# A change to a kernel

A Trainium2 kernel in raw Bass. Each change is traced through the code before it is run; then its result is given, and at the end why.

## The inputs

From the reference program:

~~~python
kernel_name = 'mk_decoder_postln_d1_seqx_r4_b8bfa3'
~~~

The reference program's inputs, by name, type and shape:

~~~text
x: float32 [4, 512, 256]
ctx_1024: float32 [4, 512, 256]
L0_attn_w_q: float32 [256, 256]
L0_attn_w_k: float32 [256, 256]
L0_attn_w_v: float32 [256, 256]
L0_attn_w_o: float32 [256, 256]
L0_xattn_w_sim: float32 [768]
L0_xattn_b_sim: float32 [1]
L0_xattn_W_qv: float32 [1024, 256]
L0_xattn_b_qv: float32 [256]
L0_ffn_router_w: float32 [160, 256]
L0_ffn_expert_bias: float32 [160]
L0_ffn_w_gate: float32 [160, 128, 256]
L0_ffn_w_down: float32 [160, 256, 128]
L0_ffn_w_gate_shared: float32 [128, 256]
L0_ffn_w_down_shared: float32 [256, 128]
~~~

## The kernel

This version passes the check below. Parts that the changes do not touch are left out, as marked.

~~~python
from contextlib import ExitStack
import concourse.bass as bass
from concourse import mybir
F32 = mybir.dt.float32
F32R = mybir.dt.float32r
BF16 = mybir.dt.bfloat16
I32 = mybir.dt.int32
U32 = mybir.dt.uint32
ALU = mybir.AluOpType
ACT = mybir.ActivationFunctionType
AX = mybir.AxisListType.X
P = 128
B, S, D = 4, 512, 256
DC = D // P
TT = S // P
HEADS, DH = 16, 16
HG = 4
NG = HEADS // HG
STEPS = B * NG
# ... lines 20 to 60 left out
    before = {"p": 0, "t": sizes["p"] * PAIRS_IN[h], "o": sizes["p"] * PAIRS_IN[h] + sizes["t"] * TWINS_IN[h]}[kind]
    first = before + sizes[kind] * KINDS[ENTRIES_OF[h].start:j].count(kind)
# ... lines 63 to 74 left out
RING = 4
HALF = P // 2
def repeated(ap, at, count):
    shape = list(ap.shape)
    return ap.unsqueeze(at).broadcast_to(shape[:at] + [count] + shape[at:])
class At:
# ... lines 81 to 83 left out
        self.slot = k % ring
        self.fixed = isinstance(i, int)
    def back(self, by):
        return At(self.i, self.k - by, self.ring)
    def group(self, count):
        return self.i * (self.ring // count) + self.k // count
    def uses(self):
        return self.i + (self.k // self.ring + 1)
    def within(self, count):
        return not self.fixed or 0 <= self.n < count
    def first(self, count=1):
        return self.fixed and self.n < count
class Past(At):
# ... lines 97 to 99 left out
    def within(self, count):
        return self.k < self.ring
    def back(self, by):
        return Past(self.i, self.k - by, self.ring)
# ... lines 104 to 111 left out
def attend(nc, xt, wq, wk, wv, ident_d, Q, K, qd, kd, od, fill, pool, pool_filled, prefetch, first_heads):
    NE = TT * HG
    NT = 3
# ... lines 115 to 122 stand in the diff
        sb = lambda n, s, d=F32: ctx.enter_context(nc.sbuf_tensor(n, s, d))
        sem = lambda n: ctx.enter_context(nc.semaphore(n))
        V = sb("a_v", [P, B, TT, HEADS * 2 * DH])
        mx = sb("a_mx", [P, RING, TT, P])
        ident = sb("a_ident", [P, P])
        E = sb("a_e", [P, NE, S])
        hi = sb("a_hi", [P, NP, S], F32R)
# ... lines 130 to 136 stand in the diff
        piece_bank = lambda b, r: psT[:, (UPFRONT * TT + (b - UPFRONT) * (NP + TT) + r) % NT]
        part_bank = lambda b, n: psS[:, n // 2, n % 2] if b < UPFRONT else piece_bank(b, n)
        value_bank = lambda b, t: (psT[:, (b * TT + t) % NT] if b < UPFRONT else piece_bank(b, NP + t))[:, 0:D]
        const_in = sem("a_const_in")
        x_in = [sem(f"a_x_in{b}") for b in range(B)]
        w_in = [sem(f"a_w_in_{n}") for n in "qkv"]
        v_ones, mx_zero, fill_zero, shift_zero, shift_one = (
            sem(f"a_{n}") for n in ("v_ones", "mx_zero", "fill_zero", "shift_zero", "shift_one"))
        qk_made, v_made, hi_done, lo_done, v_done = (
            sem(f"a_{n}") for n in ("qk_made", "v_made", "hi_done", "lo_done", "v_done"))
        part_stored = [sem(f"a_part_stored{n}") for n in range(NP)]
        group_in = [sem(f"a_group_in{r}") for r in range(RING)]
# ... lines 149 to 155 stand in the diff
        LAST = STEPS + 3
        run = lambda eng, step: run_steps(eng, step, RING, RING, (STEPS - RING) // RING - 1, LAST)
        block = ctx.enter_context(nc.Block(no_gpsimd_drain=True))
        @block.sync
        def _(sp):
# ... lines 161 to 166 left out
            sp.dma_start(ident[:], ident_d).then_inc(const_in, 16)
            def store_parts(b):
                for n in range(NP):
                    to = (qd, kd)[n // 2][2 * b + n % 2].rearrange("s e h g q -> s (e h g) q")
                    for part, (src, done) in enumerate(((hi, hi_done), (lo, lo_done))):
                        sp.wait_ge(done, NP * b + n + 1)
                        sp.dma_start(to[part], src[:, n].bitcast(F32)).then_inc(part_stored[n], 16)
            def load(at):
# ... lines 175 to 177 left out
                if not at.first(RING):
                    sp.wait_ge(rescored, NE * (at.n - (RING - 1)))
# ... lines 180 to 182 left out
                for u in range(2):
                    at0 = HALF * u
                    Qf, Kf = Q[:, at.slot, u::2].bitcast(F32), K[:, at.slot, u::2].bitcast(F32)
                    sp.dma_start(Qf[at0:at0 + 2 * DH], rows(qd, 0, 2, u)).then_inc(here, 16)
                    sp.dma_start(Qf[at0 + 2 * DH:at0 + 3 * DH], rows(qd, 1, 2, u)).then_inc(here, 16)
                    sp.dma_start(Qf[at0 + 3 * DH:at0 + 4 * DH], rows(qd, 0, 1, u)).then_inc(here, 16)
                    sp.dma_start(Kf[at0:at0 + 2 * DH], rows(kd, 0, 2, u)).then_inc(here, 16)
                    sp.dma_start(Kf[at0 + 2 * DH:at0 + 4 * DH], rows(kd, 0, 2, u)).then_inc(here, 16)
# ... lines 191 to 194 left out
            def step(at):
                if at.back(-1).within(STEPS):
                    load(at.back(-1))
# ... lines 198 to 208 stand in the diff
                    for i in range(FILLS // STEPS):
                        row = (at.n * (FILLS // STEPS) + i) * (FILL_ROWS * P)
                        sp.dma_start(pool[bass.ds(row, FILL_ROWS * P)].rearrange("(p k) r -> p (k r)", p=P),
# ... lines 212 to 221 stand in the diff
            nc.gpsimd.memset(ones, 1.0).then_inc(v_ones, 1)
            nc.gpsimd.memset(fill[:], 0.0).then_inc(fill_zero, 1)
            nc.gpsimd.memset(mx[:], 0.0).then_inc(mx_zero, 1)
# ... lines 225 to 227 left out
            for hh in range(HG):
                row = HALF * (1 - hh % 2) + 2 * DH * (hh // 2)
                nc.gpsimd.memset(K[main(1 - hh % 2), :, hh].bitcast(F32), 0.0).then_inc(shift_zero, 1)
                pool_eng.wait_ge(shift_zero, hh + 1)
                nc.gpsimd.memset(K[row:row + 1, :, hh].bitcast(F32), 1.0).then_inc(shift_one, 1)
                pool_eng.wait_ge(shift_one, hh + 1)
            def step(at):
                if at.within(STEPS):
                    if not at.first(RING):
                        pool_eng.wait_ge(rescored, NE * (at.n - (RING - 1)))
# ... lines 238 to 242 left out
        def _(pe):
            def read(j):
# ... lines 245 to 247 left out
                else:
                    pe.wait_ge(v_done, TT * b + r - NP + 1)
# ... lines 250 to 279 left out
            def score(at, i):
# ... lines 281 to 285 left out
                for u in range(2):
                    hh = 2 * pair + u
# ... lines 288 to 290 left out
            def turn_maxima(at):
                pe.wait_ge(maxed, TILE_PAIRS * (at.n + 1))
                if at.first():
                    pe.wait_ge(mx_zero, 1)
                    pe.wait_ge(v_done, B * TT)
                else:
                    pe.wait_ge(expd, (at.n - 1) * NE + 2)
                for qt in range(TT):
# ... lines 299 to 315 stand in the diff
                nc.tensor.matmul(psT[:, BANK[k]], K[:, at.slot, hh, kt * P:(kt + 1) * P],
                                 Q[:, at.slot, hh], start=True, stop=True).then_inc(rescored, 1)
            def weigh(at, kt):
                pe.wait_ge(expd, at.n * NE + HG * (kt + 1))
                if kt == 0 and not at.first():
                    pe.wait_ge(o_copied, at.n)
                for hh in range(HG):
                    rows = slice(2 * DH * hh, 2 * DH * (hh + 1))
                    head = at.n % NG * HG + hh
# ... lines 325 to 341 stand in the diff
                if finishing:
                    pe.wait_ge(shifted0, f.n + 1)
                    pe.wait_ge(shifted1, f.n + 1)
                if scoring:
                    pe.wait_ge(group_in[at.slot], 16 * LOADS * at.uses())
                    pe.wait_ge(zeroed, 2 * at.n + 2)
                    if at.first():
                        pe.wait_ge(shift_one, HG)
                for i in range(TILE_PAIRS):
# ... lines 351 to 356 left out
                        turn_maxima(m)
                    if scoring:
# ... lines 359 to 366 stand in the diff
                    turn_maxima(m)
            for b in range(UPFRONT):
# ... lines 369 to 373 left out
        def _(act):
            def split(b):
                for n in range(NP):
# ... lines 377 to 379 left out
                    nc.scalar.activation(hi[:, n], part_bank(b, n), ACT.Copy).then_inc(hi_done, 1)
                for t in range(TT):
# ... lines 382 to 384 left out
                    nc.scalar.activation(V[:, b, t].rearrange("p (h e) -> p h e", h=HEADS)[:, :, 0:DH],
                                         value_bank(b, t).rearrange("p (h e) -> p h e", h=HEADS),
                                         ACT.Copy).then_inc(v_done, 1)
            def shift(at):
                act.wait_ge(turned, at.n + 1)
                nc.scalar.activation(Q[main(1), at.slot, 0::2], repeated(psT[main(1), TURNED], 1, 2), ACT.Copy,
                                     scale=-1.0).then_inc(shifted0, 1)
# ... lines 392 to 398 stand in the diff
                turning, finishing, ending = (a.within(STEPS) for a in (m, f, g))
                if at.first(B - UPFRONT):
# ... lines 401 to 404 left out
                for i in range(NE):
                    if finishing:
                        act.wait_ge(rescored, f.n * NE + (i + 1))
                        if not f.first() and i % HG == 0:
                            act.wait_ge(weighed, f.n * TT - (TT - 1 - i // HG))
                        nc.scalar.activation(E[:, i], psT[:, BANK[i]], ACT.Exp, scale=DH ** -0.5).then_inc(expd, 1)
# ... lines 411 to 418 left out
        def _(dve):
            def split(b, n):
                if b >= 1:
                    dve.wait_ge(part_stored[n], 16 * 2 * b)
# ... lines 423 to 436 stand in the diff
                                        ALU.mult).then_inc(shifted1, 1)
            def step(at):
                for i in range(TILE_PAIRS):
                    if at.first(B - UPFRONT) and i < NP:
                        split(UPFRONT + at.n, i)
                    if at.within(STEPS):
                        qt, pair = divmod(i, 2)
                        dve.wait_ge(scored, at.n * TILE_PAIRS + (i + 1))
                        if at.first() and i == 0:
                            dve.wait_ge(mx_zero, 1)
                        nc.vector.tensor_reduce(mx[:, at.slot, qt, 2 * DH * pair::HALF], psS[:, pair], AX,
# ... lines 448 to 455 stand in the diff
            run(dve, step)
        return range(const_in.num, inverted.num + 1)
class Order:
    def __init__(self, eng, sem):
        self.eng, self.sem, self.n = eng, sem, 0
    def do(self, ins):
        self.n += 1
        ins.then_inc(self.sem, 1)
    def sync(self, but=0):
        self.eng.wait_ge(self.sem, self.n - but)
    def hold(self):
        self.sync()
        self.n += 1
        self.eng.sem_inc(self.sem, 1)
# ... lines 470 to 499 left out
def normalize(nc, out, h, y, shift, done):
    for i in range(TT):
        nc.scalar.activation(out[:, i], h[:, i], ACT.Identity, scale=y[:, i:i + 1],
                             bias=shift[:, i:i + 1]).then_inc(done, 1)
CONSTS = {"ident": P, "below": P, "far": EXPERTS, "home": EXPERTS, "expert": EXPERTS, "entry": 2, "slot": TOP_K * TT}
COL = {}
for _name, _n in CONSTS.items():
    COL[_name] = slice(sum(CONSTS[k] for k in COL), sum(CONSTS[k] for k in COL) + _n)
N_CONST = sum(CONSTS.values())
class MixInputs:
    def __init__(self, nc, ctx, consts, wo, wqv, wr, w, cols, rowsb, x, ctx_t, ctx_r):
        sb = lambda n, s: ctx.enter_context(nc.sbuf_tensor(n, s, F32))
        self.C, self.Wo, self.Wqv = sb("m_c", [P, N_CONST]), sb("m_wo", [P, DC, D]), sb("m_wqv", [P, 4 * DC, D])
        self.Wr = sb("m_wr", [P, DC, EXPERTS])
# ... lines 514 to 520 stand in the diff
        self.sources = consts, wo, wqv, wr, w, cols, rowsb, x, ctx_t, ctx_r
# ... lines 522 to 528 stand in the diff
            sp.dma_start(dst[:], src).then_inc(self.const_in, 16)
        sp.dma_start(self.X[:], x[0]).then_inc(self.x_in, 16)
        sp.dma_start(self.CT[:], ctx_t[0]).then_inc(self.ct_in, 16)
        sp.dma_start(self.CR[:], ctx_r[0]).then_inc(self.cr_in, 16)
        for dst, src in ((self.Wqv, wqv), (self.Wr, wr), (self.Ws, w[EXPERTS])):
            sp.dma_start(dst[:], src).then_inc(self.weights_in, 16)
def mix(nc, inputs, x, ctx_t, ctx_r, od, rows, place, dispatch, last_sent, tables, w, pool, pool_filled, spent):
    with ExitStack() as ctx:
        sb = lambda n, s, d=F32: ctx.enter_context(nc.sbuf_tensor(n, s, d))
        sem = lambda n: ctx.enter_context(nc.semaphore(n))
        C, Wo, Wqv, Wr, Ws, Cols, Rb = (
            inputs.C, inputs.Wo, inputs.Wqv, inputs.Wr, inputs.Ws, inputs.Cols, inputs.Rb)
        X, CT, CR = inputs.X, inputs.CT, inputs.CR
        const_in, weights_in, x_in, ct_in, cr_in = (
            inputs.const_in, inputs.weights_in, inputs.x_in, inputs.ct_in, inputs.cr_in)
# ... lines 544 to 550 stand in the diff
        A, AT = sb("m_a", [P, TT, S]), sb("m_at", [P, TT, S])
        GS, XS = A, inputs.tokens()
        W1 = sb("m_w1", [P, DC, D])
# ... lines 554 to 558 left out
        junk1, junk = sb("m_junk1", [P, D]), sb("m_junk", [P, EXPERTS])
# ... lines 560 to 581 left out
        reach, single = (sb(f"m_{n}", [P, 3]) for n in ("reach", "single"))
        spread = sb("m_spread", [P, COLUMNS, P])
        last_i = sb("m_last_i", [P, 3], I32)
# ... lines 585 to 591 stand in the diff
        hq_made, hq_done, pr_done, mixed, measured2, normed2, x2_turned, x2t_done = (sem(f"m_{n}") for n in ("hq_made", "hq_done", "pr_done", "mixed", "measured2", "normed2", "x2_turned", "x2t_done"))
        routed, lg_done, pr_made, mask_done, ranked, ranks_read = (sem(f"m_{n}") for n in ("routed", "lg_done", "pr_made", "mask_done", "ranked", "ranks_read"))
        rows_done = sem("m_rows_done")
        sent = [sem(f"m_sent{r}") for r in range(2)]
        spread_done, tables_spread, tables_done = (sem(f"m_{n}") for n in ("spread_done", "tables_spread", "tables_done"))
        shared_gated, shared_silu, shared_made, shared_added = (
            sem(f"m_shared_{n}") for n in ("gated", "silu", "made", "added"))
        ordered1, ordered2 = sem("m_ordered1"), sem("m_ordered2")
        dispatching, probs_seen = sem("m_dispatching"), sem("m_probs_seen")
        ones_set, below_set, state_set = sem("m_ones_set"), sem("m_below_set"), sem("m_state_set")
        block = ctx.enter_context(nc.Block(no_gpsimd_drain=True))
        def run(eng, start, step):
            start(0)
            for n in range(B + 1):
                step(n, n < B, n > 0, n < B - 1)
# ... lines 607 to 615 stand in the diff
                sp.dma_start(CT[:], ctx_t[b]).then_inc(ct_in, 16)
                sp.wait_ge(hq_made, DC * b)
                sp.dma_start(CR[:], ctx_r[b]).then_inc(cr_in, 16)
# ... lines 619 to 663 left out
        def _(pe):
# ... lines 665 to 667 left out
            def turn(src, bank, done, ready=None, at=0):
                for t in range(TT):
                    if ready is not None:
                        pe.wait_ge(ready, at + (t + 1))
                    for c in range(DC):
# ... lines 673 to 683 stand in the diff
                    nc.tensor.matmul(h[:, t], ident, X[:, t], start=True, stop=False)
                    for c in range(DC):
                        last = nc.tensor.matmul(h[:, t], OT[:, c, t * P:(t + 1) * P], Wo[:, c],
                                                start=False, stop=c == DC - 1)
                    last.then_inc(projected, 1)
            def turn_x1(b):
                turn(X1, 0, x1_turned, normed, b * TT)
# ... lines 691 to 700 left out
            def gate(b):
                for c in range(DC):
                    last = nc.tensor.matmul(ps[:, GATES[b]], Ws[:, c * INTER:(c + 1) * INTER], X2T[:, b, c],
                                            start=c == 0, stop=c == DC - 1)
                last.then_inc(shared_gated, 1)
            def share(b):
                pe.wait_ge(shared_silu, SHARED_AFTER[b])
                out = two(SHARES[b])
                for t in range(TT):
# ... lines 710 to 716 stand in the diff
                tile = lambda t: n * TT + (t + 1)
                if not part_b:
                    gate(3)
# ... lines 720 to 760 left out
                nc.tensor.transpose(ps[0:1, 4, 0:P], um[:], ident).then_inc(um_turned, 1)
                turn_row(TT - 2)
                pe.wait_ge(g_done, n + 1)
                nc.tensor.matmul(ps[:, 4, P:P + 1], ones32[0:1, :], g[:], start=True, stop=True).then_inc(g_spread, 1)
# ... lines 765 to 775 left out
                for c in range(DC):
                    for t in range(TT):
                        last = nc.tensor.matmul(ps[:, 5, c:c + 1], X1[:, t, c * P:(c + 1) * P], eb[:, t:t + 1],
# ... lines 779 to 784 left out
                    pe.wait_ge(ranks_read, n)
                parts = [(X1T, W1, 0, c) for c in range(DC)] + [(HQ, Wqv, DC, c) for c in range(DC)] + \
# ... lines 787 to 794 stand in the diff
                            pe.wait_ge(hq_done, DC * n + DC)
                        if t == 0 and k == 2 * DC:
                            pe.wait_ge(pr_done, n + 1)
                        last = nc.tensor.matmul(h[:, t], src[:, c, t * P:(t + 1) * P], W[:, at + c],
                                                start=False, stop=k == len(parts) - 1)
                    last.then_inc(mixed, 1)
                if part_a:
# ... lines 802 to 813 left out
                if part_a:
                    turn_x1(n + 1)
            run(pe, start, step)
        @block.scalar
        def _(act):
# ... lines 819 to 829 stand in the diff
                    last = nc.scalar.activation(ET[:, c], ps[:, c], ACT.Identity, scale=w3[:, c:c + 1], bias=w2[:, c:c + 1])
                last.then_inc(x1t_done, 1)
# ... lines 832 to 838 stand in the diff
            def step(n, part_b, part_c, part_a):
                tile = lambda t: n * TT + (t + 1)
                if part_b:
                    def exp_row(i):
                        act.wait_ge(row_maxed, tile(i))
                        nc.scalar.activation(A[:, i], ps[:, SIMILAR[i]], ACT.Exp, bias=nmax[:, i:i + 1],
                                             accum_out=rsum[:, i:i + 1]).then_inc(row_expd, 1)
                    def scale_row(i):
                        act.wait_ge(row_inverted, tile(i))
                        nc.scalar.activation(A[:, i], A[:, i], ACT.Copy, scale=rinv[:, i:i + 1]).then_inc(row_scaled, 1)
                    def copy_row(i):
                        act.wait_ge(row_turned, tile(i))
                        nc.scalar.activation(AT[:, :, i * P:(i + 1) * P],
                                             ps[:, 6 + i % 2].rearrange("p (j q) -> p j q", j=TT),
                                             ACT.Copy).then_inc(at_done, 1)
# ... lines 854 to 864 left out
                if part_b:
                    for c in range(DC):
                        act.wait_ge(hq_made, DC * n + (c + 1))
                        nc.scalar.activation(HQ[:, c], ps[:, 2 + c], ACT.Copy).then_inc(hq_done, 1)
                    nc.scalar.activation(ready[:, n:n + 1], Cols[:, 0:1], ACT.Sigmoid)
                if not part_b:
                    for b in range(B):
# ... lines 872 to 879 stand in the diff
                for c in range(DC):
                    last = nc.scalar.activation(X2T[:, n, c], ps[:, 6 + c], ACT.Copy)
                last.then_inc(x2t_done, 1)
                if part_a:
# ... lines 884 to 887 left out
                if part_a:
# ... lines 889 to 891 left out
        def _(dve):
            dve.wait_ge(const_in, 16 * 4)
            dve.wait_ge(ones_set, 3)
            nc.vector.tensor_copy(slots[:], C[:, COL["slot"]].rearrange("p (t k) -> p t k", t=TT)).then_inc(state_set, 1)
# ... lines 896 to 901 left out
            dve.wait_ge(state_set, 8)
            o1, o2 = Order(dve, ordered1), Order(dve, ordered2)
# ... lines 904 to 909 stand in the diff
            def use_x1(b):
                dve.wait_ge(normed, TT * (b + 1))
                o1.do(nc.vector.tensor_tensor(X1b[:], X1[:], repeated(bqv, 1, TT), ALU.add))
                for t in range(TT):
                    o1.do(nc.vector.tensor_tensor_reduce(out=junk1[:], in0=X1[:, t], in1=w1b, scale=1.0, scalar=0.0,
# ... lines 915 to 920 stand in the diff
                tile = lambda t: n * TT + (t + 1)
                do1, sync1 = o1.do, o1.sync
                do, sync = o2.do, o2.sync
                before, total = two(RANKS), ps[:, TOTAL, P:P + EXPERTS]
# ... lines 925 to 1170 left out
                def row_max(i):
                    dve.wait_ge(similar, tile(i))
                    nc.vector.tensor_reduce(nmax[:, i:i + 1], ps[:, SIMILAR[i]], AX, ALU.max, negate=True).then_inc(row_maxed, 1)
                def invert_row(i):
                    dve.wait_ge(row_expd, tile(i))
                    nc.vector.reciprocal(rinv[:, i:i + 1], rsum[:, i:i + 1]).then_inc(row_inverted, 1)
# ... lines 1177 to 1202 left out
                if part_b:
                    dve.wait_ge(um_turned, n + 1)
                    nc.vector.tensor_reduce(g[:], ps[0:1, 4, 0:P], AX, ALU.max).then_inc(g_done, 1)
                if part_c:
                    count_rows()
                if part_b:
                    dve.wait_ge(g_spread, n + 1)
                    nc.vector.tensor_scalar(ng[:], ps[:, 4, P:P + 1], -1.0, None, ALU.mult).then_inc(ng_done, 1)
# ... lines 1211 to 1229 left out
                if part_b:
                    for c in range(DC):
                        dve.wait_ge(hq_done, DC * n + (c + 1))
                        last = nc.vector.tensor_tensor(PR[:, c], HQ[:, c], X1T[:, c], ALU.mult)
# ... lines 1234 to 1239 stand in the diff
                    dve.sem_inc(measured2, 1)
                if part_a:
# ... lines 1242 to 1244 left out
                if part_a:
# ... lines 1246 to 1254 left out
class Tables:
    def __init__(self, nc, ctx, X):
        self.nc, self.X = nc, X
        sb = lambda n, s, d: ctx.enter_context(nc.sbuf_tensor(n, s, d))
# ... lines 1259 to 1262 left out
        self.w_in, self.x_in = ([ctx.enter_context(nc.semaphore(f"e_{n}_in{r}")) for r in range(RING_E)] for n in "wx")
# ... lines 1264 to 1273 left out
    def load_weights(self, eng, w, slot, experts):
        for place, column in zip(WEIGHTS_FOR[slot], EXPERTS_FOR[slot]):
            eng.dma_start(self.W[:, place], w[bass.ds(experts[column], 1)].rearrange("a p n -> (a p) n")).then_inc(self.w_in[slot], 16)
    def load_rows(self, sp, pool, slot, pages):
        pairs, loads, place, here = PAIRS_IN[HALF_OF[slot]], LOADS_FOR[slot], PLACE_OF[slot], self.x_in[slot]
        if KINDS[slot] == "p":
            for k in range(2):
                number = pages[k * pairs + loads.start // 2]
                sp.dma_start(self.X[:, place + k], pool[bass.ds(number * P, P)]).then_inc(here, 16)
        elif KINDS[slot] == "t":
            for k in range(2):
                number = pages[loads.start + k]
                sp.dma_start(self.X[SHORT * k:SHORT * (k + 1), place], pool[bass.ds(number * P, SHORT)]).then_inc(here, 16)
        else:
            sp.dma_start(self.X[:, place], pool[bass.ds(pages[loads.start] * P, P)]).then_inc(here, 16)
def experts(nc, tokens, tables, w, pool, contrib):
# ... lines 1290 to 1308 left out
        bank = lambda j: j % RING_E % banks
# ... lines 1310 to 1313 left out
    with ExitStack() as ctx:
        sb = lambda n, s, d=F32: ctx.enter_context(nc.sbuf_tensor(n, s, d))
        sem = lambda n: ctx.enter_context(nc.semaphore(n))
        ident = tokens.ident
        W, w_in = tables.W, tables.w_in
        X, Y = tables.X, tokens.C[:].rearrange("p r t k d -> p (r t k) d")
        weight, dest = sb("e_weight", [P, RESULTS * PAGES_E]), sb("e_dest", [P, RESULTS * PAGES_E], U32)
        same, chosen_w, chosen_d = (sb(f"e_{n}", [P, max(pages_in), TOP_K]) for n in ("same", "chosen_w", "chosen_d"))
        slot = sb("e_slot", [P, max(pages_in)])
# ... lines 1323 to 1329 left out
        sent, freed = ([sem(f"e_{n}{h}") for h in range(HALVES)] for n in ("sent", "freed"))
        picked, turned, xt_done, gated, silu_done, downed, y_done = (
            sem(f"e_{n}") for n in ("picked", "turned", "xt_done", "gated", "silu_done", "downed", "y_done"))
        picking, sending, w_loading, x_loading = (sem(f"e_{n}") for n in ("picking", "sending", "w_loading", "x_loading"))
# ... lines 1334 to 1345 left out
        block = ctx.enter_context(nc.Block(no_gpsimd_drain=True))
# ... lines 1347 to 1369 left out
        def _(pe):
            def step(at):
                if at.within(ALL):
                    pe.wait_ge(x_in[at.slot], 16 * loads_of[at.slot] * at.uses())
# ... lines 1374 to 1382 left out
                if f.within(ALL):
                    pe.wait_ge(w_in[f.slot], 16 * weights_of[f.slot] * f.uses())
# ... lines 1385 to 1389 left out
                    for k, place in enumerate(WEIGHTS_FOR[f.slot]):
                        for c in range(DC):
                            at0 = c * n + k * own
# ... lines 1393 to 1409 left out
        def _(dve):
            def pick(at, part):
# ... lines 1412 to 1425 left out
                if part == 2:
                    dve.wait_ge(picking, hn * ORDERED + 3)
                    if not at.first(RING_E):
                        dve.wait_ge(freed[h], at.uses() - 1)
# ... lines 1430 to 1471 left out
        def _(pool_eng):
            def step(at):
                f = at.back(DOWN_LAG)
                if f.within(ALL):
                    if at_entry(f) == 0 and not f.first(RING_E):
                        pool_eng.wait_ge(sent[half(f)], 16 * pages_in[half(f)] * (f.uses() - 1))
# ... lines 1478 to 1489 left out
class Tokens:
    RING = 2
    def __init__(self, nc, ctx, inputs, contrib):
        self.ident, self.X, self.contrib = inputs.C[:, COL["ident"]], inputs.tokens(), contrib
        self.C = ctx.enter_context(nc.sbuf_tensor("c_c", [P, self.RING, TT, TOP_K, D], F32))
        self.c_in = [ctx.enter_context(nc.semaphore(f"c_c_in{r}")) for r in range(self.RING * TT)]
    def load(self, sp, n):
        slot, rows = n % (self.RING * TT), self.contrib[n * P * TOP_K:(n + 1) * P * TOP_K]
        sp.dma_start(self.C[:, slot // TT, slot % TT], rows.rearrange("(p k) d -> p k d", k=TOP_K)).then_inc(self.c_in[slot], 16)
def combine(nc, tokens, out):
    RING = tokens.RING
    BY_PE = 4
    with ExitStack() as ctx:
        sb = lambda n, s, d=F32: ctx.enter_context(nc.sbuf_tensor(n, s, d))
        sem = lambda n: ctx.enter_context(nc.semaphore(n))
        Cn, c_in = tokens.C, tokens.c_in
        X, ident = tokens.X, tokens.ident
# ... lines 1507 to 1510 left out
        ps = ctx.enter_context(nc.psum_tensor("c_ps", [P, RING * TT, S], F32))
        summed = sem("c_summed")
        stored = [sem(f"c_stored{r}") for r in range(RING)]
        ordered, paired, reduced, joined, added, measured, normed, finished, ended = (
            sem(f"c_{n}") for n in (
                "ordered", "paired", "reduced", "joined", "added", "measured", "normed", "finished", "ended"))
        block = ctx.enter_context(nc.Block(no_gpsimd_drain=True))
# ... lines 1518 to 1543 left out
        def _(act):
            for b in range(B):
                r = b % RING
                act.wait_ge(measured, b + 1)
                if b >= RING:
                    act.wait_ge(stored[r], 16 * (b // RING))
# ... lines 1550 to 1554 left out
                act.dma_start(out[b].rearrange("(t p) d -> p t d", p=P)[:, 0:own.stop],
                              Y[:, r, 0:own.stop]).then_inc(stored[r], 16)
            for r in range(RING):
                act.wait_ge(stored[r], 16 * (B // RING))
        @block.vector
        def _(dve):
            o = Order(dve, ordered)
            for b in range(B):
# ... lines 1563 to 1565 left out
                for t in range(TT):
# ... lines 1567 to 1578 left out
                    nc.vector.tensor_tensor(H[:, r, t], Part[:, t % 2], ps[:, r * TT + t, 0:D], ALU.add).then_inc(added, 1)
# ... lines 1580 to 1584 left out
            dve.wait_ge(stored[r], 16 * (B // RING - 1))
            for t in range(TT // 2, TT):
                nc.vector.tensor_scalar(Y[:, r, t], H[:, r, t], y[:, r, t:t + 1], shift[:, r, t:t + 1],
                                        ALU.mult, ALU.add).then_inc(finished, 1)
# ... lines 1589 to 1595 stand in the diff
        pool_filled = ctx.enter_context(nc.semaphore("pool_filled"))
        inputs = MixInputs(nc, ctx, consts, wo, wqv, wr, w, cols, rowsb, x, ctx_t, ctx_r)
        with ExitStack() as heads:
            Q, K = (heads.enter_context(nc.sbuf_tensor(n, [P, RING, HG, S], F32R)) for n in ("a_q", "a_k"))
            fill = heads.enter_context(nc.sbuf_tensor("fill", [P, FILL_ROWS * ROW], F32))
            spent = attend(nc, xt, wq, wk, wv, consts[:, COL["ident"]], Q, K, qd, kd, od, fill, pool, pool_filled,
                           inputs.load, lambda sp: inputs.load_heads(sp, od[0]))
        X = ctx.enter_context(nc.sbuf_tensor("rows", [P, max(PAGES_E, B * TT), ROW], F32))
        rows = X[:, 0:B * TT].rearrange("p (b t) r -> p b t r", b=B)
        last_sent = ctx.enter_context(nc.semaphore("last_sent"))
# ... lines 1606 to 1635 left out
    I = {k: np.asarray(v) for k, v in inputs.items()}
# ... lines 1637 to 1664 left out
~~~

## The check

Each version is built for the chip and then run in the instruction-level simulator with its race detector on. The run must end, and the outputs must be finite and agree with the reference within bounds. A version can fail by a data race, a semaphore race, a deadlock, NaN or inf, wrong values, a read of memory that it has not written, or a refusal by the build. The simulator fills memory that was never written with NaN and refuses most reads of bytes that still belong to an earlier tile. The race detector takes semaphore waits and drains, with what follows from them, as order. Queue order serves between TensorE's matmuls and transposes, except in the row-tile case below; on another engine it does not order a compute instruction's write after an earlier compute instruction's read, whatever the distance. It also counts as data races, when nothing orders them, two engines on one PSUM bank and 32-partition quadrant, reads included; two matmuls from different row tiles of one tiling mode into one bank and quadrant; and two Pool instructions in which different Q7 cores both read or both write the same 16 partitions, the cores being counted from each operand's start partition. A wait on an engine's compute instruction covers its earlier compute instructions. Most reads of SBUF or PSUM bytes last written under another tensor's name are refused, padding included.

## Change 1, to the kernel above

~~~diff
--- before.py
+++ after.py
@@ -115,8 +115,11 @@
     TILE_PAIRS = TT * HG // 2
     NP = 4
     TURNED = 1
-    BANK = [(k + (k >= 4) + (k >= 6)) % NT for k in range(NE)]
-    BEFORE = [None] * 3 + [0, 2, 3, 4, 5, None, 6, 7, 8, 9, 10, 11, 12]
+    BANK = [(k + (k >= 4)) % NT for k in range(NE)]
+    AFTER = 6
+    LAST_OF = [max(k for k in range(NE) if BANK[k] == n) for n in range(NT)]
+    BEFORE = [max((j for j in range(k) if BANK[j] == BANK[k]), default=None) for k in range(NE)]
+    STORES = 2 * HG
     UPFRONT = 2
     main = lambda u: slice(HALF * u, HALF * (u + 1))
     with ExitStack() as ctx:
@@ -130,7 +133,7 @@
         xT = E[:, 0:B * DC].rearrange("p (b c) s -> p b c s", b=B)
         Wq, Wk, Wv = (E[:, B * DC + n].rearrange("p (c d) -> p c d", c=DC) for n in range(3))
         lo = E[:, NE - NP:NE].bitcast(F32R)
-        O, On, inv = sb("a_o", [P, S]), sb("a_on", [P, TT, HG, DH]), sb("a_inv", [P, TT, HG])
+        O, Oinv = sb("a_o", [P, S]), sb("a_oinv", [P, S])
         psS = ctx.enter_context(nc.psum_tensor("a_psS", [P, 2, 2, S], F32))
         psT = ctx.enter_context(nc.psum_tensor("a_psT", [P, NT, S], F32))
         psO = ctx.enter_context(nc.psum_tensor("a_psO", [P, S], F32))
@@ -149,7 +152,7 @@
         scored, maxed, turned, shifted0, shifted1 = (
             sem(f"a_{n}") for n in ("scored", "maxed", "turned", "shifted0", "shifted1"))
         rescored, expd, weighed = sem("a_rescored"), sem("a_expd"), sem("a_weighed")
-        o_copied, o_turned, divided, stored = sem("a_o_copied"), sem("a_o_turned"), sem("a_divided"), sem("a_stored")
+        o_copied, stored = sem("a_o_copied"), sem("a_stored")
         zeroing, zeroed = sem("a_zeroing"), sem("a_zeroed")
         inverted = sem("a_inverted")
         LOADS = 10
@@ -198,11 +201,13 @@
                 if at.first(B - UPFRONT):
                     store_parts(UPFRONT + at.n)
                 if at.back(3).within(STEPS):
-                    sp.wait_ge(divided, at.n - 2)
                     g = at.back(3)
-                    cols = slice(g.slot * HG * DH, (g.slot + 1) * HG * DH)
-                    sp.dma_start(od[bass.ds(g.uses() - 1, 1), :, :, cols].rearrange("a p t e -> (a p) t e"),
-                                 On[:].rearrange("p t h e -> p t (h e)")).then_inc(stored, 16)
+                    for part, (src, done) in enumerate(((O, o_copied), (Oinv, inverted))):
+                        sp.wait_ge(done, at.n - 2)
+                        for hh in range(HG):
+                            at0 = 2 * DH * hh + DH * part
+                            sp.dma_start(od[bass.ds(g.uses() - 1, 1), part, g.slot, hh].rearrange("a e q -> (a e) q"),
+                                         src[at0:at0 + DH]).then_inc(stored, 16)
                 if at.first():
                     sp.wait_ge(fill_zero, 1)
                 if at.within(STEPS):
@@ -212,10 +217,10 @@
                                      fill[:]).then_inc(pool_filled, 16)
                 if at.fixed and at.n == STEPS:
                     prefetch(sp)
-                    sp.wait_ge(stored, 16 * (STEPS - 2))
+                    sp.wait_ge(stored, 16 * STORES * (STEPS - 2))
                     first_heads(sp)
             run(sp, step)
-            sp.wait_ge(stored, 16 * STEPS)
+            sp.wait_ge(stored, 16 * STORES * STEPS)
         @block.gpsimd
         def _(pool_eng):
             ones = V[:].rearrange("p b t (h e) -> p (b t h) e", e=2 * DH)[:, :, DH:]
@@ -299,17 +304,14 @@
                     last = nc.tensor.transpose(psT[:, TURNED, qt * P:(qt + 1) * P], mx[:, at.slot, qt], ident[:])
                 last.then_inc(turned, 1)
             def rescore(at, k):
-                m, g = at.back(-1), at.back(1)
-                if k < NT:
-                    if at.first():
-                        pe.wait_ge(v_done, B * TT)
-                    else:
-                        pe.wait_ge(expd, at.n * NE - (NT - 1 - k))
-                elif BEFORE[k] is not None:
+                m = at.back(-1)
+                if BEFORE[k] is not None:
                     pe.wait_ge(expd, at.n * NE + BEFORE[k] + 1)
-                elif g.within(STEPS):
-                    pe.wait_ge(divided, g.n + 1)
+                elif at.first():
+                    pe.wait_ge(v_done, B * TT)
                 else:
+                    pe.wait_ge(expd, (at.n - 1) * NE + LAST_OF[BANK[k]] + 1)
+                if k == AFTER and m.within(STEPS):
                     pe.wait_ge(shifted0, m.n + 1)
                     pe.wait_ge(shifted1, m.n + 1)
                 kt, hh = divmod(k, HG)
@@ -325,17 +327,6 @@
                     last = nc.tensor.matmul(psO[rows], V[:, at.n // NG, kt, head * 2 * DH:(head + 1) * 2 * DH],
                                             E[:, kt * HG + hh], start=kt == 0, stop=kt == TT - 1)
                 last.then_inc(weighed, 1)
-            def turn_values(at):
-                m, f = at.back(-2), at.back(-1)
-                pe.wait_ge(o_copied, at.n + 1)
-                if m.within(STEPS):
-                    pe.wait_ge(shifted0, m.n + 1)
-                    pe.wait_ge(shifted1, m.n + 1)
-                elif f.within(STEPS):
-                    pe.wait_ge(expd, f.n * NE + 2)
-                for t in range(TT):
-                    last = nc.tensor.transpose(psT[:, TURNED, t * P:(t + 1) * P], O[:, t * P:(t + 1) * P], ident[:])
-                last.then_inc(o_turned, 1)
             def step(at):
                 m, f, g = at.back(1), at.back(2), at.back(3)
                 scoring, turning, finishing, ending = (a.within(STEPS) for a in (at, m, f, g))
@@ -359,8 +350,6 @@
                         score(at, i)
                     if ending and i == 0:
                         weigh(g, TT - 1)
-                    if ending and i == 2:
-                        turn_values(g)
                     if finishing and i in (3, 5, 7):
                         weigh(f, (i - 3) // 2)
                 if turning and not finishing:
@@ -392,7 +381,7 @@
             def copy_values(at):
                 act.wait_ge(weighed, TT * (at.n + 1))
                 if not at.first():
-                    act.wait_ge(o_turned, at.n)
+                    act.wait_ge(stored, 16 * STORES * at.n)
                 nc.scalar.activation(O[:], psO[:], ACT.Copy).then_inc(o_copied, 1)
             def step(at):
                 m, f, g = at.back(1), at.back(2), at.back(3)
@@ -423,14 +412,11 @@
                 dve.wait_ge(hi_done, NP * b + n + 1)
                 nc.vector.tensor_tensor(lo[:, n], part_bank(b, n), hi[:, n].bitcast(F32),
                                         ALU.subtract).then_inc(lo_done, 1)
-            def divide(at):
-                dve.wait_ge(o_turned, at.n + 1)
+            def invert(at):
+                dve.wait_ge(o_copied, at.n + 1)
                 if not at.first():
-                    dve.wait_ge(stored, 16 * at.n)
-                o = psT[:, TURNED].rearrange("p (t h e) -> p t h e", t=TT, h=HG)
-                nc.vector.reciprocal(inv[:], o[:, :, :, DH]).then_inc(inverted, 1)
-                dve.wait_ge(inverted, at.n + 1)
-                nc.vector.tensor_tensor(On[:], o[:, :, :, 0:DH], repeated(inv[:], 3, DH), ALU.mult).then_inc(divided, 1)
+                    dve.wait_ge(stored, 16 * STORES * at.n)
+                nc.vector.reciprocal(Oinv[:], O[:]).then_inc(inverted, 1)
             def shift(at):
                 dve.wait_ge(turned, at.n + 1)
                 nc.vector.tensor_scalar(Q[main(0), at.slot, 1::2], repeated(psT[main(0), TURNED], 1, 2), -1.0, None,
@@ -448,8 +434,8 @@
                                                 ALU.max).then_inc(maxed, 1)
                     if at.back(1).within(STEPS) and i == (0 if at.back(2).within(STEPS) else TILE_PAIRS - 1):
                         shift(at.back(1))
-                    if at.back(3).within(STEPS) and i == 2:
-                        divide(at.back(3))
+                    if at.back(3).within(STEPS) and i == 1:
+                        invert(at.back(3))
             for b in range(UPFRONT):
                 for n in range(NP):
                     split(b, n)
@@ -514,7 +500,7 @@
         self.Ws = sb("m_ws", [P, DC * INTER + D])
         self.Cols = sb("m_cols", [P, DC * 2 + 1])
         self.Rb = sb("m_rowsb", [P, 2 * D + EXPERTS])
-        self.O, self.o_in = sb("m_o", [P, TT, D]), ctx.enter_context(nc.semaphore("m_o_in"))
+        self.O, self.OT, self.o_in = sb("m_o", [P, TT, D]), sb("m_ot", [P, DC, S]), ctx.enter_context(nc.semaphore("m_o_in"))
         self.X, self.CT, self.CR = sb("m_x", [P, TT, D]), sb("m_ct", [P, DC, S]), sb("m_cr", [P, TT, D])
         self.const_in, self.weights_in, self.x_in, self.ct_in, self.cr_in = (
             ctx.enter_context(nc.semaphore(f"m_{n}")) for n in ("const_in", "weights_in", "x_in", "ct_in", "cr_in"))
@@ -522,7 +508,8 @@
     def tokens(self):
         return self.O[:], self.X[:], self.CT[:].rearrange("p c (a d) -> p (c a) d", d=D), self.CR[:]
     def load_heads(self, sp, o):
-        sp.dma_start(self.O[:], o).then_inc(self.o_in, 16)
+        for to, part in ((self.O[:].rearrange("p t d -> p (t d)").rearrange("p (c q) -> p c q", c=DC), 0), (self.OT[:], 1)):
+            sp.dma_start(to, o[part].rearrange("(c g) h e q -> (g h e) c q", c=DC)).then_inc(self.o_in, 16)
     def load(self, sp):
         consts, wo, wqv, wr, w, cols, rowsb, x, ctx_t, ctx_r = self.sources
         for dst, src in ((self.C, consts), (self.Wo, wo), (self.Cols, cols), (self.Rb, rowsb)):
@@ -544,7 +531,7 @@
         ones, below = sb("m_ones", [P, P], BF16), sb("m_below", [P, P], BF16)
         ones32, ones_row = sb("m_ones32", [P, P]), sb("m_ones160", [P, EXPERTS])
         O, o_in = inputs.O, inputs.o_in
-        OT = sb("m_ot", [P, DC, S])
+        OT, heads = inputs.OT, O[:].rearrange("p t d -> p (t d)").rearrange("p (c q) -> p c q", c=DC)
         X1, X1b = (sb(f"m_{n}", [P, TT, D]) for n in ("x1", "x1b"))
         X1T, ET, HQ, PR = (sb(f"m_{n}", [P, DC, S]) for n in ("x1t", "et", "hq", "pr"))
         X2T = sb("m_x2t", [P, B, DC, S])
@@ -585,7 +572,7 @@
         ps = ctx.enter_context(nc.psum_tensor("m_ps", [P, 8, S], F32))
         two = lambda n: ps[:, n:n + 2].rearrange("p a (t c) -> p (a t) c", t=2)
         ident = C[:, COL["ident"]]
-        o_turned, ot_done = sem("m_o_turned"), sem("m_ot_done")
+        ot_done = sem("m_ot_done")
         projected, measured, normed, x1_turned, x1t_done = (sem(f"m_{n}") for n in ("projected", "measured", "normed", "x1_turned", "x1t_done"))
         similar, row_maxed, row_expd, row_inverted, row_scaled, row_turned, at_done = (sem(f"m_{n}") for n in ("similar", "row_maxed", "row_expd", "row_inverted", "row_scaled", "row_turned", "at_done"))
         um_done, um_turned, g_done, g_spread, ng_done, eb_done, hc_summed, w1_done = (sem(f"m_{n}") for n in ("um_done", "um_turned", "g_done", "g_spread", "ng_done", "eb_done", "hc_summed", "w1_done"))
@@ -607,9 +594,8 @@
         @block.sync
         def _(sp):
             def load_a(b):
-                sp.wait_ge(o_turned, b)
+                sp.wait_ge(projected, TT * b)
                 inputs.load_heads(sp, od[b])
-                sp.wait_ge(projected, TT * b)
                 sp.dma_start(X[:], x[b]).then_inc(x_in, 16)
             def load_b(b):
                 sp.wait_ge(similar, TT * b)
@@ -673,11 +659,8 @@
                         last = nc.tensor.transpose(ps[:, bank + c, t * P:(t + 1) * P],
                                                    src[:, t, c * P:(c + 1) * P], ident)
                 last.then_inc(done, 1)
-            def turn_heads(b):
-                pe.wait_ge(o_in, b * 16 + 16)
-                turn(O, 0, o_turned)
             def project_heads(b):
-                pe.wait_ge(ot_done, b + 1)
+                pe.wait_ge(ot_done, DC * (b + 1))
                 pe.wait_ge(x_in, b * 16 + 16)
                 h = two(2)
                 for t in range(TT):
@@ -710,7 +693,6 @@
                     last = nc.tensor.matmul(out[:, t], GS[:, b, t * P:(t + 1) * P], Ws[:, DC * INTER:], start=True, stop=True)
                 last.then_inc(shared_made, 1)
             def start(b):
-                turn_heads(b)
                 project_heads(b)
                 turn_x1(b)
             def step(n, part_b, part_c, part_a):
@@ -787,8 +769,6 @@
                     [(PR, Wqv, 2 * DC, c) for c in range(DC)]
                 h = two(4)
                 for t in range(TT):
-                    if t == 1 and part_a:
-                        turn_heads(n + 1)
                     nc.tensor.matmul(h[:, t], ident, X1b[:, t], start=True, stop=False)
                     for k, (src, W, at, c) in enumerate(parts):
                         if t == 0 and k == DC:
@@ -819,11 +799,6 @@
             act.wait_ge(const_in, 16 * 4)
             nc.scalar.activation(below[:], C[:, COL["below"]], ACT.Copy).then_inc(below_set, 1)
             w2, w3 = Cols[:, 0:DC], Cols[:, DC:2 * DC]
-            def copy_heads(b):
-                act.wait_ge(o_turned, b + 1)
-                for c in range(DC):
-                    last = nc.scalar.activation(OT[:, c], ps[:, c], ACT.Copy)
-                last.then_inc(ot_done, 1)
             def copy_x1(b):
                 act.wait_ge(x1_turned, b + 1)
                 for c in range(DC):
@@ -832,7 +807,6 @@
                 for c in range(DC):
                     nc.scalar.activation(X1T[:, c], ps[:, c], ACT.Copy)
             def start(b):
-                copy_heads(b)
                 act.wait_ge(measured, b + 1)
                 normalize(nc, X1, two(2), y, shift, normed)
                 copy_x1(b)
@@ -872,8 +846,6 @@
                         act.wait_ge(shared_gated, b + 1)
                         nc.scalar.activation(GS[:, b], ps[:, GATES[b]], ACT.Silu).then_inc(shared_silu, 1)
                     return
-                if part_a:
-                    copy_heads(n + 1)
                 act.wait_ge(measured2, n + 1)
                 normalize(nc, rows[:, n, :, 0:D], two(4), y[:, TT:], shift[:, TT:], normed2)
                 act.wait_ge(x2_turned, n + 1)
@@ -904,6 +876,10 @@
             w1b, bqv, ebias = Rb[:, 0:D], Rb[:, D:2 * D], Rb[:, 2 * D:]
             bsim = Cols[:, 2 * DC:2 * DC + 1]
             flat = lambda a: a.rearrange("p t e -> p (t e)")
+            def divide_heads(b):
+                dve.wait_ge(o_in, 32 * (b + 1))
+                for c in range(DC):
+                    nc.vector.tensor_tensor(OT[:, c], heads[:, c], OT[:, c], ALU.mult).then_inc(ot_done, 1)
             def measure_heads(b):
                 statistics(nc, o1, two(2), st, mv, v, y, shift, t4[:], lambda t: dve.wait_ge(projected, b * TT + ((t | 1) + 1)))
                 dve.sem_inc(measured, 1)
@@ -915,6 +891,7 @@
                                                          op0=ALU.mult, op1=ALU.add, accum_out=dots[:, t:t + 1]))
                     o1.sync()
             def start(b):
+                divide_heads(b)
                 measure_heads(b)
                 use_x1(b)
             def step(n, part_b, part_c, part_a):
@@ -1234,6 +1211,8 @@
                     last.then_inc(pr_done, 1)
                 if part_c:
                     keep()
+                if part_a:
+                    divide_heads(n + 1)
                 if part_b:
                     statistics(nc, o1, two(4), st, mv, v, y[:, TT:], shift[:, TT:], t4[:],
                                lambda t: dve.wait_ge(mixed, tile(t | 1)))
@@ -1589,7 +1568,7 @@
 def decoder_layer(nc, xt, x, ctx_t, ctx_r, wq, wk, wv, wo, wqv, wr, cols, rowsb, w, consts, out):
     dram = lambda n, s, d=F32: nc.dram_tensor(n, s, d, kind="Internal").ap()
     qd, kd = (dram(n, [STEPS // 2, 2, DH, HG, 2, S]) for n in ("q_parts", "k_parts"))
-    od = dram("o_heads", [B, P, TT, D])
+    od = dram("o_heads", [B, 2, NG, HG, DH, S])
     pool = dram("row_pool", [POOL_ROWS, ROW])
     contrib = dram("contributions", [TOKENS * TOP_K, D])
     with ExitStack() as ctx:
~~~

### Trace

1. Hunks in order.
   - BANK loses its second shift. AFTER, LAST_OF, a computed BEFORE and STORES = 8 appear.
   - On and inv give way to Oinv [P, S].
   - Semaphores o_turned and divided go.
   - SP stores eight [16, 512] pieces a step into `od`. The two `stored` totals scale by 8.
   - rescore gets new waits, and turn_values goes.
   - copy_values waits on `stored`. divide becomes invert, at i == 1.
   - OT moves to MixInputs, and load_heads becomes two DMAs.
   - The mix's o_turned, turn_heads and copy_heads go. `ot_done` comes from DVE divide_heads, at start and after keep(). load_a waits on `projected` first.
   - `od` is now [B, 2, NG, HG, DH, S].

2. Bank table by hand, NT = 3. k = 0..15 gives 0,1,2,0,2,0,1,2,0,1,2,0,1,2,0,1. LAST_OF = [14, 15, 13]. BEFORE = None ×3, then 0,2,3,1,4,5,6,7,8,9,10,11,12. Bank 1, which is TURNED, is free from k=1 to k=6.

3. Does each rescore wait for the last reader of its bank?
   - At step f=1, k=0 waits `expd` 0·16+14+1 = 15, k=1 waits 16 and k=2 waits 14.
   - k=3 waits 17, which is exp 0 of this step. k=6 waits 18, which is exp 1.
   - For f=0 the three first banks take `v_done` 16, and k=3 onward take `expd` 1 and up.
   - ACT runs the exps in order, so these counts name the right reads.

4. Can the maxima in bank 1 be overwritten, or overwrite scores?
   - turn_maxima(m) waits `expd, (at.n - 1) * NE + 2`, so exp 1 of f has read bank 1.
   - k=6 then waits shifted0 and shifted1 for m, so both readers have finished.
   - At f=15, m=16 is outside STEPS and no maxima exist, so the guard drops the wait.
   - For f=0 the maxima of step 0 are covered by `pe.wait_ge(shifted0, f.n + 1)` at the head of the step.
   - Lines 351 to 356, with the place of turn_maxima in the loop, are left out. The removed turn_values at i == 2 waited for shifted(m), so in the passing code the maxima come no later than i == 2. With weigh(f, 0) at i == 3 the pace is two rescores per i, which puts k=6 at i == 3.

5. Could the k=6 wait deadlock? ACT's shift(m) must come before exp 6. The old turn_values blocked PE on the same shift before k=6, so the kept ACT order meets this. DVE's shift(m) stands at i == 0, ahead of invert. PE's scoring of a later pair needs earlier maxima only, and DVE yields maxed 0 and 1 before it stops in invert.

6. Can copy_values and the stores wait on each other?
   - For g=0 (step 3) ACT copies with no `stored` wait. DVE waits `o_copied` 1 and inverts. SP waits 1 and 1, then issues 8 DMAs, giving 128.
   - For g=1 ACT waits 128·1. SP's loads before the g=0 store, in step 3, need only earlier rescored and `part_stored` totals.
   - In a middle step n=9, SP loads 10 under `rescored` 16·7. PE completed that in step 8.
   - In the last step n=18, g=15 waits 128·15. SP made those in steps 3 to 17. No cycle appears.

7. Is O or Oinv reused too early? O(g+1) is written after `stored` 128·(g+1). That total includes the Oinv DMAs, which SP issued after `inverted` g+1, so DVE's read of O is finished too. Oinv is rewritten under the same total.

8. Can a `stored` wait be met by the wrong increments? DVE waits 128·g while SP may already be sending O of g. But ACT passed 128·g before its o_copied increment, and DVE waited for that increment, so the level was already reached by the right DMAs. At n=16 SP has issued g=0..13, 14 steps, and it waits 128·14, everything issued. The end waits 128·16 = 2048. The Trainium skill does not say what a semaphore's ceiling is.

9. Layout. weigh puts head hh on partitions 32hh..32hh+31: V has values in its first 16 columns and ones in the next 16. So O[32hh:+16] holds numerators and Oinv[32hh+16:+16] holds the reciprocals of 16 equal sums. The destination `od[uses-1, part, slot, hh]` is [1,16,512], rearranged to [16,512], matching the source. The other Oinv rows invert ordinary nonzero values and are not stored.

10. Loading. "(c g) h e q -> (g h e) c q" with c=2 gives partition 64g+16h+e and feature 128c+partition. That is what the old transposes gave OT[:, c], and Wo is unchanged. (g h e) merges with stride S. `heads` is m_o viewed as [P,2,512], 1024 elements, the same view on both sides. The DMA steps partitions in dim 0 only.

11. divide_heads. Two DMAs make 32 per batch, and DVE waits 32, 64, 96, 128. Both inputs are fp32 SBUF from partition 0, and the in-place output names the same elements as in1. It increments `ot_done` twice, and PE waits 2·(b+1). Before the first read O and OT were written whole, under their own names, by first_heads.

12. Refill order. load_a(b) waits `projected` 4b. Project b-1 needed ot_done 2b, so DVE's reads of O and OT and PE's reads of OT and X are over. The next load's increments on o_in cannot meet the earlier wait.

13. Lost ordering from copy_heads. project_heads(n+1) writes banks 2 and 3, where ACT reads HQ. PE itself waits `hq_done, DC * n + DC` inside the mix, at t == 0. DVE's divide also follows its hq_done waits. Banks 0 and 1 are now first touched by turn_x1, which waits `normed`. ACT's earlier reads of those banks precede that. `ranks_read` is waited on before the mix.

14. Does divide_heads(n+1) stall for ever? SP's load needs projected 4(n+1), which was made before step n. Formerly PE needed the same load before t=1 of the mix, ahead of `mixed`, so SP's hidden order cannot put that load behind the mix result. divide_heads(3) also runs on DVE in n=2. Shared results follow in step 4, after project 3, so reuse of O as token storage is later. The writer lines are left out.

15. Space. During attention, growth is OT 4096 + Oinv 2048 − On 1024 − inv 64 = 5056 bytes. Mix is level. Experts and combine keep OT, +4096. FILL_ROWS, ROW and the expert ring are not printed, so neither total can be formed. The printed attention tensors (Q+K 65536, V and E 65536, mx 8192, hi 8192, O+Oinv 4096, ident 512) make 152064, with the mix inputs on top, so some room seems to remain under about 208 KiB.

16. Semaphore range. const_in to inverted still encloses the attention semaphores, with inverted last.

17. Weighing. No ordering, value or shape fault was found. The riskiest new access is rescore k=6 into the bank of the turned maxima, closed by the shifted0 and shifted1 waits at AFTER. Next comes reuse of O, closed by `act.wait_ge(stored, 16 * STORES * at.n)`. What remains is unseen space in the experts phase and the hidden loop lines. The forecast is a pass.

Verdict before the run: it passes the check (chance of passing: 83 in 100).

### Result

The version passed the check. It also gave the right result on a Trainium2 chip.

## Why change 1 passed

A near version failed with a data race:

~~~text
PsumBankConflict: PSUM bank conflict (core 0): Activation READ(a_psO) and the earlier DVE READ(a_psO) both use PSUM bank 7, partitions 0-31, and nothing orders them: the earlier instruction is DVE instruction #44 and engine Activation is only synchronized with DVE instructions through #41.
Prior Instruction I-3256 : DVE Reciprocal wait:S[a_weighed]>=4 out=[dt.float32@a_oinv_set:[[512, 128], [1, 512]]] in=[dt.float32@a_psO_set:[[512, 128], [1, 512]]]  update:S[a_inverted]++1
[cut]
~~~

From that version to this one:

~~~diff
--- before.py
+++ after.py
@@ -322,5 +322,4 @@
                 if kt == 0 and not at.first():
                     pe.wait_ge(o_copied, at.n)
-                    pe.wait_ge(inverted, at.n)
                 for hh in range(HG):
                     rows = slice(2 * DH * hh, 2 * DH * (hh + 1))
@@ -415,8 +414,8 @@
                                         ALU.subtract).then_inc(lo_done, 1)
             def invert(at):
-                dve.wait_ge(weighed, TT * (at.n + 1))
+                dve.wait_ge(o_copied, at.n + 1)
                 if not at.first():
                     dve.wait_ge(stored, 16 * STORES * at.n)
-                nc.vector.reciprocal(Oinv[:], psO[:]).then_inc(inverted, 1)
+                nc.vector.reciprocal(Oinv[:], O[:]).then_inc(inverted, 1)
             def shift(at):
                 dve.wait_ge(turned, at.n + 1)
@@ -434,8 +433,8 @@
                         nc.vector.tensor_reduce(mx[:, at.slot, qt, 2 * DH * pair::HALF], psS[:, pair], AX,
                                                 ALU.max).then_inc(maxed, 1)
-                    if at.back(3).within(STEPS) and i == 0:
-                        invert(at.back(3))
                     if at.back(1).within(STEPS) and i == (0 if at.back(2).within(STEPS) else TILE_PAIRS - 1):
                         shift(at.back(1))
+                    if at.back(3).within(STEPS) and i == 1:
+                        invert(at.back(3))
             for b in range(UPFRONT):
                 for n in range(NP):
~~~

`a_psO` is the eighth PSUM bank: `a_psS` fills four and `a_psT` three, so it is bank 7, the one in the message. In the near version DVE's `invert` waited on `weighed` and ran `nc.vector.reciprocal(Oinv[:], psO[:])`. ACT's `copy_values` waits on the same `weighed` total and reads `psO` too, so both reads may run at once. The message shows exactly this: the Reciprocal with `S[a_weighed]>=4`, and an Activation READ with nothing between them.

In this version `nc.scalar.activation(O[:], psO[:], ACT.Copy).then_inc(o_copied, 1)` is the only reader of `psO` among the printed lines. DVE does `dve.wait_ge(o_copied, at.n + 1)` and inverts the SBUF copy `O`. PE's next `weigh` waits `o_copied`. `O` is rewritten only after `act.wait_ge(stored, 16 * STORES * at.n)`, a total that includes the `Oinv` stores, which SP issued after `inverted`.

The deciding rule comes from the message and from the Trainium skill's PSUM page: two engines on one bank and quadrant collide, reads included. That page measured ScalarE-read with VectorE-read raising the error on trn2. The near version on a chip: not run.

The trace in hindsight. The forecast was right. Steps 6 and 7 decided it: DVE waits `o_copied`, reads `O`, and `O` is reused only after the stores. The trace never asked who reads `psO`. That is the place where the near version broke, and step 17 ranks the turned maxima first instead. The "BANK", "expd", 128·g, 2048, 5056 and 152064 figures all recount correctly. Step 4 rested on left-out lines and a guessed pace of two rescores per i. Steps 14 and 15 also leaned on unprinted lines. The result settles those doubts, space and the `stored` total of 2048 included, on the simulator and in the chip's right result.

To carry over. When an added instruction on a second engine starts from the same semaphore total as an existing PSUM reader, check whether both read one bank and quadrant. Reading an SBUF copy after the copier's increment removes that pair.
